# A change to a kernel

A Trainium2 kernel in raw Bass for eight cores. Each change is traced through the code before it is run; then its result is given, and at the end why.

## The inputs

From the reference program:

~~~python
kernel_name = 'mk_flamingo_gated_d1_seqx_r4_1bb2ea'
~~~

The reference program's inputs, by name, type and shape, before any split over the cores:

~~~text
x: float32 [4, 512, 256]
ctx_1024: float32 [4, 1601, 256]
g_xattn: float32 [1]
g_ffn: float32 [1]
L0_xattn_wq: float32 [256, 256]
L0_xattn_bq: float32 [256]
L0_xattn_wk: float32 [256, 256]
L0_xattn_bk: float32 [256]
L0_xattn_wv: float32 [256, 256]
L0_xattn_bv: float32 [256]
L0_xattn_wo: float32 [256, 256]
L0_xattn_bo: float32 [256]
L0_ffn_Wr: float32 [256, 8]
L0_ffn_br: float32 [8]
L0_ffn_W1: float32 [8, 256, 1024]
L0_ffn_b1: float32 [8, 1024]
L0_ffn_W2: float32 [8, 1024, 256]
L0_ffn_b2: float32 [8, 256]
~~~

## The kernel

This version passes the check below. Parts that the changes do not touch are left out, as marked.

~~~python
import concourse.bass as bass
from concourse import mybir
from contextlib import ExitStack
fp32 = mybir.dt.float32
f32r = mybir.dt.float32r
bf16 = mybir.dt.bfloat16
ALU = mybir.AluOpType
ACT = mybir.ActivationFunctionType
AX = mybir.AxisListType
NCORES = 8
H = 16
def flamingo_rows(nc, x, ctxT, wq, wk, wv, wo, cols, rows, ident_in, Wr, W1, W2, b2, out):
    S, D = x.shape
    T = ctxT.shape[1]
    E, F = W1.shape[0], W1.shape[2]
    DK = D // H
    KT = D // 128
    ST = S // 128
    FT = F // 128
    EPS = 1e-5
    THRESH = 1e-9
    TW = T + T % 2
    NCH = 4
    CHUNK = [0] + [TW - (NCH - 1 - c) * (TW // NCH // 2 * 2) for c in range(NCH)]
    CW = max(CHUNK[c + 1] - CHUNK[c] for c in range(NCH))
    HALF_AT = CHUNK[NCH // 2]
    TP = 128
    TN = -(-T // TP)
    KPARTS = (0, 0, 1)
    QPARTS = (0, 1, 0)
    NB = len(KPARTS)
    SLOTS = 4
    HR_ = DK * SLOTS
    MAX_HI, MAX_LO = NB, SLOTS + NB
    HG = 2
    NG = H // HG
    GP = 128 // (HG * DK)
    STRIP = 32
    VC = DK + 1
    PAR = 128 // (HG * STRIP)
    STEPS = -(-TN // PAR)
    PR = 4
    BK, BQ, BV, B1 = 0, KT, 2 * KT, 3 * KT
    NCOLS = 3 * KT + E * FT
    BO, BR, GX, GF = 0, D, D + E, D + E + 1
    NROWS = D + E + 2
    def tile_rows(n):
        return min(TP, T - n * TP)
    def step_tiles(step):
        return range(PAR * step, min(PAR * step + PAR, TN))
    def chunk(c):
        return slice(CHUNK[c], CHUNK[c + 1])
    def width(c):
        return CHUNK[c + 1] - CHUNK[c]
    def real_width(c):
        return min(CHUNK[c + 1], T) - CHUNK[c]
    with ExitStack() as es:
        def buf(stack, name, shape, dt=fp32):
            return stack.enter_context(nc.sbuf_tensor(name, shape, dt))
        sems = {}
        def S_(name):
            if name not in sems:
                sems[name] = es.enter_context(nc.semaphore(name))
            return sems[name]
        psum = es.enter_context(nc.psum_tensor("psum", [128, 8 * 512], fp32))
# ... lines 66 to 70 left out
        ident_r = buf(es, "ident_r", [128, 128], f32r)
# ... lines 72 to 124 left out
        NKEEP = 1
        HR = 4
        att = ExitStack()
        k_st = buf(att, "k_st", [128, NG, TW], f32r)
        q_st = buf(att, "q_st", [128, NG, S], f32r)
# ... lines 130 to 137 left out
        HEAD = [("k", 0, 0), ("k", 1, 0), ("x",), ("v", 0), ("q",), ("k", 0, 1), ("k", 0, 2), ("k", 0, 3), ("v", 1),
                ("k", 1, 1)]
        REST = [("k", 1, 2), ("v", 2), ("k", 1, 3), ("v", 3), ("v", 4), ("v", 5), ("v", 6)]
        JOBS = HEAD + REST
        NJ = len(JOBS)
        RING = 4
        job_at = {job: i for i, job in enumerate(JOBS)}
        LOWS = [job for job in JOBS if job[0] != "v"]
        low_at = {job: i for i, job in enumerate(LOWS)}
        def wait_low(eng, job):
            eng.wait_ge(S_("low_made"), low_at[job] + 1)
        def stack_k(eng, g, first, end, done):
            m, hp = divmod(g, GP)
            eng.wait_ge(S_("rows_set"), g + 2)
            for j in range(NB):
                eng.dma_start(k_st[j:128:SLOTS, g, CHUNK[first]:CHUNK[end]].bitcast(fp32),
                              kp[KPARTS[j]][hp:128:GP, m, CHUNK[first]:CHUNK[end]].bitcast(fp32))\
                   .then_inc(S_(done), 16)
        def stack_q(eng, m):
            eng.wait_ge(S_("rows_set"), 1)
            for j in range(NB):
                eng.dma_start(q_st[j:128:SLOTS, GP * m:GP * m + GP, :].bitcast(fp32),
                              qp[QPARTS[j]][:, m, :].bitcast(fp32))\
                   .then_inc(S_(f"q_in{m}"), 16)
        def wait_k(eng, g, c):
            eng.wait_ge(S_("k_in_first" if g == 0 and c < NCH // 2 else f"k_in{g}"), 16 * NB)
        def wait_q(eng, m):
            eng.wait_ge(S_(f"q_in{m}"), 16 * NB)
        def ring_bank(job):
            return bank[4 + job_at[job] % RING]
        UNITS = ST * NCH
        LEAD, TURN_AFTER = 4, 2
        def units(g, first, end):
            order = [(st, c) for c in range(NCH) for st in range(ST)]
            return [("unit", g, *u, i) for i, u in enumerate(order)][first:end] if g < NG else []
        def with_turn(g, more):
            return more + units(g + 1, 0, TURN_AFTER) + [("turn", g)] + units(g + 1, TURN_AFTER, LEAD)
        PRO = with_turn(0, units(0, 0, UNITS))
        PRO_STEPS, todo = [], list(REST)
        for i, item in enumerate(PRO):
            PRO_STEPS.append(("item", item))
            if (i % 2 == 1 or item == ("turn", 0)) and todo:
                PRO_STEPS.append(("job", todo.pop(0)))
        assert not todo
        LOW_LAG = 2
        PRO_READS, waiting = [], []
        for at, (kind, what) in enumerate(PRO_STEPS):
            if kind == "job" and what in low_at:
                waiting.append((at + LOW_LAG, what))
            if kind == "item":
                PRO_READS.append(what)
            while waiting and waiting[0][0] <= at:
                PRO_READS.append(("low", waiting.pop(0)[1]))
        assert not waiting
        ITEM_PLAN = ((1, 1), (0, 1), (0, 0), (1, 0), (1, 1), (1, 0), (1, 1))
        NORM_AT, TURNED_AT = 2, 5
        GK = NG // KT
        def group_items(g):
            queue = with_turn(g + 1, units(g + 1, LEAD, UNITS)) if g + 1 < NG else []
            steps = []
            for first, second in ITEM_PLAN:
                steps.append((queue[:first], queue[first:first + second]))
                queue = queue[first + second:]
            assert not queue
            if g:
                steps[NORM_AT][0].insert(0, ("output", g - 1))
                if g % GK == 0:
                    steps[TURNED_AT][1].append(("attn", g // GK - 1))
            return steps
        ITEMS = [group_items(g) for g in range(NG)]
        THROUGH = PRO + [item for steps in ITEMS for first, second in steps for item in first + second] \
            + [("output", NG - 1), ("attn", KT - 1)]
        pos_of = {item: i for i, item in enumerate(THROUGH)}
        LAST_OUTPUT = pos_of["output", NG - 1]
        def slot_of(item):
            return slot[0] if pos_of[item] >= LAST_OUTPUT else slot[pos_of[item] % 2]
        def score_bank(gs, h):
            return bank[4 + (HG * gs + h) % 3]
        def slot_needs(item):
            p = pos_of[item]
            return p if p >= LAST_OUTPUT else p - 1
        def ctx_lo(eng, c):
            eng.wait_ge(S_("c_hi"), c + 1)
            eng.tensor_tensor(cT_lo[:, :, chunk(c)], ctx_raw[:, :, chunk(c)], cT_hi[:, :, chunk(c)].bitcast(fp32),
                              ALU.subtract).then_inc(S_("c_lo_side" if c in C_SIDE else "c_lo"), 1)
        C_SIDE = (1, 2)
        def wait_ctx(eng, c):
            side = sum(b <= c for b in C_SIDE)
            if side:
                eng.wait_ge(S_("c_lo_side"), side)
            eng.wait_ge(S_("c_lo"), c + 1 - side)
        SPLIT_STEPS = 2
        def split_maxima(eng):
            return [
                lambda: eng.tensor_copy(mpad[:, :, :, MAX_HI], mx[:, :, :]),
                lambda: eng.tensor_tensor(mpad[:, :, :, MAX_LO], mx[:, :, :], mpad[:, :, :, MAX_HI].bitcast(fp32),
                                          ALU.subtract)]
        LAG_V = 1
        PV_AFTER = [[gs - LAG_V] if gs >= LAG_V else [] for gs in range(NG * STEPS)]
        PIECES = 8
        LO_PIECES = 4
        W_FIRST = 2
        LO_FIRST = NG - LO_PIECES
        NH = E * FT
        LAG = 3
        WARM_START, WARM_TURN, WARM_NORM, WARM_SPLIT = 80, 7, 32, 4
        ROUTE_AT = 4
        GATE_STEPS = 22
        ROOT_STEP = 11
        GATES_AT = 19
        ADD_AT = {max(GATES_AT + 5 + e, 0 if e < NKEEP else (e + 1) * FT + LAG + 1): e for e in range(E - 1)}
        def expert_out(e, i):
            return bank[(3, 1)[i]][:, 0:D] if e == E - 1 else bank[2 + e % 2][:, D * i:D * i + D]
        def hi_piece(e, q):
            dst = (w1 if q < PIECES // 2 else w2)[e % 2][0]
            src = (w1_raw if q < PIECES // 2 else w2_raw)[e % 2]
            n = KT * F // (PIECES // 2)
            o = q % (PIECES // 2) * n
            return [t.rearrange("p a b -> p (a b)")[:, o:o + n] for t in (dst, src)]
        def lo_part(e, q):
            dst, raw = hi_piece(e, q)
            n = KT * F // (PIECES // 2)
            o = q % (PIECES // 2) * n
            lo = (w1 if q < PIECES // 2 else w2)[e % 2][1].rearrange("p a b -> p (a b)")[:, o:o + n]
            return lo, raw, dst
        def wait_lo(eng, e, second):
            if e == 0:
                eng.wait_ge(S_("we_lo_first"), LO_PIECES if second else LO_PIECES // 2)
            else:
                eng.wait_ge(S_("we_lo"), (e - 1) * PIECES + (PIECES if second else PIECES // 2))
        def lo_piece(e, q):
            i = 0 if q < LO_PIECES // 2 else 1
            n = KT * F // (LO_PIECES // 2)
            o = q % (LO_PIECES // 2) * n
            return [t.rearrange("p a b -> p (a b)")[:, o:o + n]
                    for t in ((w1, w2)[i][e % 2][1], (w1_raw, w2_raw)[i][e % 2], (w1, w2)[i][e % 2][0])]
        with nc.Block() as block:
            @block.sync
            def _(eng):
                def load_chunk(c):
                    end = min(CHUNK[c + 1], T)
                    eng.dma_start(ctx_raw[:, :, CHUNK[c]:end],
                                  ctxT[:, CHUNK[c]:end].rearrange("(k p) t -> p k t", p=128))\
                       .then_inc(S_(f"ctx_in{c}"), 16)
                def load_w(n, w):
                    eng.dma_start(w_raw[n][:, :, :], w.rearrange("(k p) n -> p k n", p=128))\
                       .then_inc(S_(f"w{n}_in"), 16)
                def load_expert(e):
                    if e >= 2:
                        wait_lo(eng, e - 2, False)
                    eng.dma_start(w1_raw[e % 2][:, :, :], W1[e, :, :].rearrange("(k p) f -> p k f", p=128))\
                       .then_inc(S_(f"w1_in{e % 2}"), 16)
                    if e >= 2:
                        wait_lo(eng, e - 2, True)
                    eng.dma_start(w2_raw[e % 2][:, :, :], W2[e, :, :].rearrange("(f p) d -> p f d", p=128))\
                       .then_inc(S_(f"w2_in{e % 2}"), 16)
# ... lines 294 to 333 left out
            def _(eng):
# ... lines 335 to 344 left out
                def set_rows(g):
                    eng.memset(k_st[:, g, :].bitcast(fp32), -1.0).then_inc(S_("rows_set"), 1)
                eng.memset(q_st[:, :, :].bitcast(fp32), 0.0).then_inc(S_("rows_set"), 1)
                for g in range(2):
                    set_rows(g)
                eng.wait_ge(S_("half_made"), 1)
                def inverse_deviation(n):
                    eng.wait_ge(S_("var_made"), n + 1)
                    eng.tensor_tensor(rstd[:, :], vpe[:, :], neg_half[:, :], ALU.pow).then_inc(S_("rstd_made"), 1)
                def weight_lo(n):
                    eng.wait_ge(S_(f"w{n}_hi"), 1)
                    eng.tensor_tensor(w_lo[n][:, :, :], w_raw[n][:, :, :], w_hi[n][:, :, :].bitcast(fp32),
                                      ALU.subtract).then_inc(S_(f"w{n}_split"), 1)
# ... lines 358 to 360 left out
                eng.wait_ge(S_("ident_in"), 16)
                eng.tensor_copy(ident_r[:, :], ident[:, :]).then_inc(S_("ident_made"), 1)
                eng.tensor_tensor(fold[:, :], ident[:, 0:HG * STRIP], ident[:, HG * STRIP:128], ALU.add)\
                   .then_inc(S_("ident_made"), 1)
# ... lines 365 to 367 left out
                def expert_lo(e, q):
                    dst, raw, hi = lo_piece(e, q)
                    eng.wait_ge(S_("we_hi"), e * PIECES + (q + 1) * PIECES // LO_PIECES)
                    eng.tensor_tensor(dst, raw, hi.bitcast(fp32), ALU.subtract).then_inc(S_("we_lo_first"), 1)
# ... lines 372 to 383 left out
            def _(eng):
                def weight_hi(n):
                    eng.wait_ge(S_(f"w{n}_in"), 16)
                    eng.activation(w_hi[n][:, :, :], w_raw[n][:, :, :], ACT.Copy).then_inc(S_(f"w{n}_hi"), 1)
                def ctx_hi(c):
                    eng.wait_ge(S_(f"ctx_in{c}"), 16)
                    if c == NCH - 1:
                        eng.wait_ge(S_("pad_made"), 1)
                    eng.activation(cT_hi[:, :, chunk(c)], ctx_raw[:, :, chunk(c)], ACT.Copy).then_inc(S_("c_hi"), 1)
                def evacuate(job):
                    at = job_at[job]
                    src = ring_bank(job)
                    eng.wait_ge(S_("proj_made"), at + 1)
                    if job[0] == "x":
                        eng.activation(xT_hi[:, :, :].rearrange("p k s -> p (k s)"), src, ACT.Copy)\
                           .then_inc(S_("proj_read"), 1)
                    elif job[0] == "v":
                        tiles = range(2 * job[1], min(2 * job[1] + 2, TN))
                        r = tile_rows(tiles[-1])
                        eng.wait_ge(S_("v_init"), 1)
                        eng.activation(
                            v_sb[0:r, tiles[0]:tiles[-1] + 1, :, 0:DK].rearrange("p n h c -> p (n h) c"),
                            src[0:r, 0:D * len(tiles)].rearrange("p (n c) -> p n c", c=DK), ACT.Copy)\
                           .then_inc(S_("proj_read"), 1)
                    else:
                        if job[0] == "k":
                            _, m, c = job
                            places = [(0, width(c), kp[0][:, m, chunk(c)], BK + m)]
                        else:
                            places = [(S * m, S, qp[0][:, m, :], BQ + m) for m in range(KT)]
                        for o, w, dst, b in places:
                            last = eng.activation(dst, src[:, o:o + w], ACT.Identity, bias=cols_c[:, b:b + 1])
                        last.then_inc(S_("proj_read"), 1)
                ctx_hi(0)
                weight_hi("k")
                weight_hi("q")
                eng.wait_ge(S_("cols_in"), 16)
                evacuate(("k", 0, 0))
                weight_hi("v")
                evacuate(("k", 1, 0))
                ctx_hi(1)
                evacuate(("x",))
                ctx_hi(2)
                evacuate(("v", 0))
                ctx_hi(3)
                evacuate(("q",))
                for job in JOBS[job_at["k", 0, 1]:]:
                    evacuate(job)
                    if job == ("v", 2):
                        weight_hi("o")
                        eng.wait_ge(S_("late_in"), 48)
                        eng.activation(tg[:, :], rows_b[:, GX:GX + 2], ACT.Tanh).then_inc(S_("tanh_made"), 1)
                        eng.activation(wr_hi[:, :, :], wr_raw[:, :, :], ACT.Copy).then_inc(S_("wr_hi"), 1)
                def expert_hi(e, q):
                    dst, raw = hi_piece(e, q)
                    eng.wait_ge(S_(f"w{1 if q < PIECES // 2 else 2}_in{e % 2}"), (e // 2 + 1) * 16)
                    if e >= 2:
                        eng.wait_ge(S_("h_made" if q < PIECES // 2 else "y_made"), (e - 1) * FT)
                    eng.activation(dst, raw, ACT.Copy).then_inc(S_("we_hi"), 1)
                def copy_output(g):
                    eng.wait_ge(S_("pv_step"), (g + 1) * STEPS)
                    if g:
                        eng.wait_ge(S_("slot_made"), pos_of["output", g - 1] + 1)
                    eng.activation(o_sb[:, :], pv_acc[:, 0:S], ACT.Copy).then_inc(S_("o_copied"), 1)
                def attn_hi(k):
                    eng.wait_ge(S_("slot_made"), pos_of["attn", k] + 1)
                    eng.activation(aT_hi[:, k, :], slot_of(("attn", k))[:, 0:S], ACT.Identity,
                                   bias=cols_c[:, BV + k:BV + k + 1]).then_inc(S_("attn_hi"), 1)
                piece = 0
                for g in range(NG):
                    for step in range(STEPS):
                        gs = g * STEPS + step
                        eng.wait_ge(S_("scores_made"), gs + 1)
                        tiles = step_tiles(step)
                        r = tile_rows(tiles[0])
                        for h in range(HG):
                            eng.activation(prob[gs % PR][0:r, 0:len(tiles), h, :],
                                           score_bank(gs, h)[0:r, 0:S * len(tiles)]
                                           .rearrange("p (n s) -> p n s", s=S), ACT.Exp, scale=float(DK) ** -0.5)\
                               .then_inc(S_("exp_made"), 1)
                        for item in ITEMS[g][step][1]:
                            if item[0] == "attn":
                                attn_hi(item[1])
                        if g and step == LAG_V - 1:
                            copy_output(g - 1)
                        if g >= W_FIRST and step % 2 == 0 and piece < PIECES:
                            expert_hi(0, piece)
                            piece += 1
                copy_output(NG - 1)
                attn_hi(KT - 1)
                for k in range(KT):
                    eng.wait_ge(S_("y_turned"), k + 1)
                    eng.activation(xT_hi[:, k, :], bank[k][:, 0:S], ACT.Copy).then_inc(S_("y_hi"), 1)
                def keep(e):
                    eng.wait_ge(S_("y_made"), (e + 1) * FT)
                    eng.activation(y_keep[e][:, :, :].rearrange("p i d -> p (i d)"), bank[2 + e % 2], ACT.Copy)\
                       .then_inc(S_("y_kept"), 1)
                for j in range(NH):
# ... lines 482 to 492 left out
                    if e + 1 < E:
                        expert_hi(e + 1, f)
                    if f == LAG + 1 and 1 <= e <= NKEEP:
                        keep(e - 1)
            @block.vector
            def _(eng):
                def row_stats(n):
                    for i in range(ST):
                        last = eng.bn_stats(stats[:, i, :], x_sb[:, i, :])
                    last.then_inc(S_("bn_made"), 1)
                    eng.wait_ge(S_("bn_made"), n + 1)
                    for i in range(ST):
                        last = eng.bn_aggr(mv[:, i, :], stats[:, i, :])
                    last.then_inc(S_("stats_made"), 1)
                    eng.wait_ge(S_("stats_made"), n + 1)
                    eng.tensor_scalar(vpe[:, :], mv[:, :, 1], EPS, None, ALU.add).then_inc(S_("var_made"), 1)
                def normalise(n):
                    eng.wait_ge(S_("rstd_made"), n + 1)
                    for i in range(ST):
                        eng.tensor_scalar(xn[:, i, :], x_sb[:, i, :], mv[:, i, 0:1], rstd[:, i:i + 1],
                                          ALU.subtract, ALU.mult).then_inc(S_("xn_made"), 1)
                def low_part(job):
                    src = ring_bank(job)
                    eng.wait_ge(S_("proj_read"), job_at[job] + 1)
                    if job[0] == "x":
                        last = eng.tensor_tensor(xT_lo[:, :, :].rearrange("p k s -> p (k s)"), src,
                                                 xT_hi[:, :, :].rearrange("p k s -> p (k s)").bitcast(fp32),
                                                 ALU.subtract)
                    else:
# ... lines 522 to 526 left out
                        for o, w, dst, hi, b in places:
                            last = eng.scalar_tensor_tensor(dst, src[:, o:o + w], cols_c[:, b:b + 1],
                                                            hi.bitcast(fp32), ALU.add, ALU.subtract)
                    last.then_inc(S_("low_made"), 1)
                eng.memset(warm_bf[:, :], 0.0).then_inc(S_("warm_set"), 1)
# ... lines 532 to 542 left out
                eng.tensor_tensor(w_lo["v"][:, :, :], w_raw["v"][:, :, :], w_hi["v"][:, :, :].bitcast(fp32),
                                  ALU.subtract).then_inc(S_("wv_split"), 1)
                low_part(("k", 0, 0))
                low_part(("k", 1, 0))
                low_part(("x",))
                ctx_lo(eng, 3)
                for job in LOWS[low_at["q",]:]:
                    if job in HEAD:
                        low_part(job)
                def prepare_routes():
                    eng.wait_ge(S_("tanh_made"), 1)
                    eng.wait_ge(S_("wr_hi"), 1)
                    eng.tensor_tensor(wr_lo[:, :, :], wr_raw[:, :, :], wr_hi[:, :, :].bitcast(fp32), ALU.subtract)\
                       .then_inc(S_("wr_split"), 1)
                    eng.tensor_scalar(br_half[:, :], rows_b[:, BR:BR + E], 0.5, None, ALU.mult)\
                       .then_inc(S_("br_halved"), 1)
                def maximum(g, st, c, u):
                    item = ("unit", g, st, c, u)
                    eng.wait_ge(S_("slot_made"), pos_of[item] + 1)
                    if u == 0 and g >= 2:
                        eng.wait_ge(S_("mx_made"), g - 1)
                    eng.tensor_reduce(mx2[:, g % 2, st, :, c],
                                      slot_of(item).rearrange("p (h t) -> p h t", h=HG)[:, :, 0:real_width(c)],
                                      AX.X, ALU.max).then_inc(S_("slot_read"), 1)
                    if u == UNITS - 1:
                        eng.wait_ge(S_("slot_read"), pos_of[item] + 1)
                        if g > 1:
                            eng.wait_ge(S_("late_m_step"), (g - 1) * SPLIT_STEPS)
                        eng.tensor_reduce(mx[:, :, :], mx2[:, g % 2, :, :, :], AX.X, ALU.max).then_inc(S_("mx_made"), 1)
                    if g == 0 and u == UNITS - 1:
                        eng.wait_ge(S_("mx_made"), 1)
                        eng.wait_ge(S_("mpad_zero"), 1)
                        for i, step in enumerate(split_maxima(eng)):
                            step().then_inc(S_("m_step"), 1)
                            if i + 1 < SPLIT_STEPS:
                                eng.wait_ge(S_("m_step"), i + 1)
                def maxima_in(g):
                    item = ("turn", g)
                    eng.wait_ge(S_("slot_made"), pos_of[item] + 1)
                    eng.tensor_tensor(q_st[:, g, :], slot_of(item)[:, 0:S], q_st[:, g, :].bitcast(fp32), ALU.add)\
                       .then_inc(S_("slot_read"), 1)
                    if g == 0:
                        prepare_routes()
                def divide(g):
                    item = ("output", g)
                    eng.wait_ge(S_("slot_made"), pos_of[item] + 1)
                    turned = slot_of(item)[:, 0:ST * HG * STRIP].rearrange("p (i h c) -> p i h c", i=ST, h=HG)
                    eng.reciprocal(rec[:, :, :], turned[:, :, :, DK]).then_inc(S_("rec_made"), 1)
                    eng.wait_ge(S_("rec_made"), g + 1)
                    eng.tensor_tensor(
                        a_st[:, :, g * HG * DK:(g + 1) * HG * DK].rearrange("p i (h c) -> p i h c", h=HG),
                        turned[:, :, :, 0:DK],
                        rec[:, :, :].rearrange("p i (h a) -> p i h a", a=1).broadcast_to([128, ST, HG, DK]),
                        ALU.mult).then_inc(S_("slot_read"), 1)
                def attn_lo(k):
                    item = ("attn", k)
                    eng.wait_ge(S_("attn_hi"), k + 1)
                    eng.scalar_tensor_tensor(aT_lo[:, k, :], slot_of(item)[:, 0:S], cols_c[:, BV + k:BV + k + 1],
                                             aT_hi[:, k, :].bitcast(fp32), ALU.add, ALU.subtract)\
                       .then_inc(S_("slot_read"), 1)
                READ = dict(unit=maximum, turn=maxima_in, low=low_part, output=divide, attn=attn_lo)
                for kind, *more in PRO_READS + THROUGH[len(PRO):]:
                    if (kind, *more) == ("output", NG - 1):
                        eng.scalar_tensor_tensor(
                            xn[:, :, :], rows_b[:, BO:BO + D].rearrange("p (a d) -> p a d", a=1)
                            .broadcast_to([128, ST, D]), tg[:, 0:1], x_sb[:, :, :], ALU.mult, ALU.add)\
                           .then_inc(S_("residual_made"), 1)
                    READ[kind](*more)
                eng.wait_ge(S_("o_projected"), 1)
                eng.wait_ge(S_("residual_made"), 1)
                eng.scalar_tensor_tensor(x_sb[:, :, :].rearrange("p i d -> p (i d)"), bank[2], tg[:, 0:1],
                                         xn[:, :, :].rearrange("p i d -> p (i d)"), ALU.mult, ALU.add)\
                   .then_inc(S_("x2_made"), 1)
                eng.wait_ge(S_("x2_made"), 1)
                row_stats(1)
                normalise(1)
                for k in range(KT):
                    eng.wait_ge(S_("y_hi"), k + 1)
                    eng.tensor_tensor(xT_lo[:, k, :], bank[k][:, 0:S], xT_hi[:, k, :].bitcast(fp32), ALU.subtract)\
                       .then_inc(S_("y_lo"), 1)
                def expert_lo(e, q):
                    dst, raw, hi = lo_part(e, q)
                    eng.wait_ge(S_("we_hi"), e * PIECES + q + 1)
                    eng.tensor_tensor(dst, raw, hi.bitcast(fp32), ALU.subtract).then_inc(S_("we_lo"), 1)
                def hidden_parts(j):
# ... lines 628 to 636 left out
                    if j % 2:
                        eng.wait_ge(S_("h_hi_odd"), j // 2 + 1)
                    else:
                        eng.wait_ge(S_("h_hi_even"), j // 2 + 1)
                        eng.wait_ge(S_("relu_made"), j + 1)
# ... lines 642 to 645 left out
                def gate_steps():
# ... lines 647 to 650 left out
                    eng.scalar_tensor_tensor(xs[:, :, :], bank[1][:, 0:ST * E].rearrange("p (i e) -> p i e", i=ST), 0.5,
                                             br_half[:, :].rearrange("p (a e) -> p a e", a=1)
                                             .broadcast_to([128, ST, E]), ALU.mult, ALU.add).then_inc(step, 1)
                    yield
                    eng.wait_ge(step, 1)
                    for i in range(ST):
                        eng.max(ranked[:, i, :], xs[:, i, :]).then_inc(step, 1)
                    yield
                    eng.wait_ge(step, 3)
# ... lines 660 to 667 left out
                    eng.tensor_tensor_scan(sums[:, :, :, :].rearrange("p a i e -> p (a i e)"),
                                           carry[:, :, :, :].rearrange("p a i e -> p (a i e)"),
                                           powers[:, :, :, :].rearrange("p a i e -> p (a i e)"), 0.0,
                                           ALU.mult, ALU.add).then_inc(step, 1)
                    yield
                    eng.wait_ge(step, 6)
# ... lines 674 to 682 left out
                    eng.wait_ge(step, 9)
                    eng.tensor_scalar(zz[:, :, :], zz[:, :, :], 1.0, 0.0, ALU.add, ALU.max).then_inc(step, 1)
                    yield
                    eng.wait_ge(step, 10)
# ... lines 687 to 696 left out
                    eng.wait_ge(step, 13)
                    eng.tensor_reduce(tau[:, :, :], tau_k[:, :, :], AX.X, ALU.max).then_inc(step, 1)
                    yield
                    eng.wait_ge(step, 14)
                    eng.tensor_tensor(tau[:, :, :], tau[:, :, :], ranked[:, :, 0:1], ALU.add).then_inc(step, 1)
                    yield
                    eng.wait_ge(step, 15)
# ... lines 704 to 710 left out
                    eng.wait_ge(step, 17)
                    eng.tensor_reduce(total[:, :, :], z2[:, :, :], AX.X, ALU.add).then_inc(step, 1)
                    yield
                    eng.wait_ge(step, 18)
# ... lines 715 to 724 left out
                    eng.wait_ge(step, 21)
                    eng.tensor_scalar(gate[:, :, :], gate[:, :, :], tg[:, 1:2], None, ALU.mult).then_inc(step, 1)
                    yield
                gates_in_steps = gate_steps()
                def gates_on(j):
                    if j >= ROUTE_AT:
                        next(gates_in_steps, None)
                def copy_gates():
                    eng.wait_ge(S_("gates_turned"), 1)
                    eng.tensor_copy(gT[:, :], bank[1][0:E, 0:S]).then_inc(S_("gT_made"), 1)
                def bias_rows():
                    eng.wait_ge(S_("bias_made"), 1)
                    eng.tensor_tensor(x_sb[:, :, :].rearrange("p i d -> p (i d)"),
                                      x_sb[:, :, :].rearrange("p i d -> p (i d)"), bank[0], ALU.add)\
                       .then_inc(S_("x_added"), ST)
                def add_expert(e, i, src):
                    eng.wait_ge(S_("x_added"), ST * e + i + 1)
                    op = eng.scalar_tensor_tensor(x_sb[:, i, :], src, gate[:, i, e:e + 1], x_sb[:, i, :],
                                                  ALU.mult, ALU.add)
                    op.then_inc(S_("x_added"), 1)
                def add_kept(e):
                    eng.wait_ge(S_("y_kept"), e + 1)
                    for i in range(ST):
                        add_expert(e, i, y_keep[e][:, i, :])
                def add_rows(e):
                    eng.wait_ge(S_("y_made"), (e + 1) * FT)
                    for i in range(ST):
                        add_expert(e, i, expert_out(e, i))
# ... lines 753 to 773 left out
            def _(eng):
                def stay_warm(n, dst, rows):
                    for _ in range(n):
                        last = eng.matmul(dst[:, 0:rows.shape[1]], rows[:, 0:128], rows, start=True, stop=True)
                    return last
                def three(out_ap, lhs, rhs, clear=True):
                    n = 0
                    for k in range(KT):
                        for a, c in ((0, 0), (0, 1), (1, 0)):
                            op = eng.matmul(out_ap, lhs(a, k), rhs(c, k), start=(n == 0 and clear),
                                            stop=(n == 3 * KT - 1), skip_group_check=True)
                            n += 1
                    return op
                def project(job):
                    at = job_at[job]
                    dst = ring_bank(job)
                    if at >= RING:
                        eng.wait_ge(S_("proj_read"), at - RING + 1)
                        if JOBS[at - RING] in low_at:
                            wait_low(eng, JOBS[at - RING])
                    if job[0] == "k":
                        _, m, c = job
                        eng.wait_ge(S_("wk_split"), 1)
                        wait_ctx(eng, c)
                        last = three(dst[:, 0:width(c)],
                                     lambda a, k: (w_hi, w_lo)[a]["k"][:, k, 128 * m:128 * m + 128],
                                     lambda a, k: (cT_hi, cT_lo)[a][:, k, chunk(c)])
                    elif job[0] == "x":
                        eng.wait_ge(S_("ident_in"), 16)
                        for i in range(ST):
                            eng.wait_ge(S_("xn_made"), i + 1)
                            for k in range(KT):
                                last = eng.transpose(dst[:, S * k + 128 * i:S * k + 128 * i + 128],
                                                     xn[:, i, 128 * k:128 * k + 128], ident[:, :])
                    elif job[0] == "q":
                        eng.wait_ge(S_("wq_split"), 1)
                        wait_low(eng, ("x",))
                        for m in range(KT):
                            last = three(dst[:, S * m:S * m + S],
                                         lambda a, k: (w_hi, w_lo)[a]["q"][:, k, 128 * m:128 * m + 128],
                                         lambda a, k: (xT_hi, xT_lo)[a][:, k, :], clear=(m == 0))
                    else:
                        eng.wait_ge(S_("wv_split"), 1)
                        last_row = min(2 * TP * (job[1] + 1), TW)
                        wait_ctx(eng, next(c for c in range(NCH) if CHUNK[c + 1] >= last_row))
                        for t, n in enumerate(range(2 * job[1], min(2 * job[1] + 2, TN))):
                            r = tile_rows(n)
                            last = three(dst[0:r, D * t:D * t + D],
                                         lambda a, k: (cT_hi, cT_lo)[a][:, k, n * TP:n * TP + r],
                                         lambda a, k: (w_hi, w_lo)[a]["v"][:, k, :], clear=(t == 0))
                    last.then_inc(S_("proj_made"), 1)
                def wait_slot(item):
                    if slot_needs(item) > 0:
                        eng.wait_ge(S_("slot_read"), slot_needs(item))
                def max_unit(g, st, c, u):
                    item = ("unit", g, st, c, u)
                    if u == 0:
                        wait_q(eng, g // GP)
                    if u % (UNITS // 2) == 0:
                        wait_k(eng, g, c)
                    wait_slot(item)
                    for h in range(HG):
                        rows = slice(HR_ * h, HR_ * h + HR_)
                        last = eng.matmul(slot_of(item)[:, 512 * h:512 * h + width(c)],
                                          q_st[rows, g, 128 * st:128 * st + 128], k_st[rows, g, chunk(c)],
                                          start=True, stop=True)
                    last.then_inc(S_("slot_made"), 1)
                def turn_max(g):
                    item = ("turn", g)
                    eng.wait_ge(S_("ident_made"), 2)
                    if g == 0:
                        eng.wait_ge(S_("m_step"), SPLIT_STEPS)
                    else:
                        eng.wait_ge(S_("late_m_step"), g * SPLIT_STEPS)
                    wait_slot(item)
                    for i in range(ST):
                        last = eng.matmul(slot_of(item)[:, 128 * i:128 * i + 128],
                                          mpad[:, i, :, :].rearrange("p h r -> p (h r)"), ident_r[:, :],
                                          start=True, stop=True)
                    last.then_inc(S_("slot_made"), 1)
                def turn_output(g):
                    item = ("output", g)
                    eng.wait_ge(S_("o_copied"), g + 1)
                    wait_slot(item)
                    w = HG * STRIP
                    for i in range(ST):
                        last = eng.matmul(slot_of(item)[:, w * i:w * i + w], o_sb[:, 128 * i:128 * i + 128],
                                          fold[:, :], start=True, stop=True)
                    last.then_inc(S_("slot_made"), 1)
                def turn_attn(k):
                    item = ("attn", k)
                    eng.wait_ge(S_("slot_read"), pos_of["output", GK * k + GK - 1] + 1)
                    wait_slot(item)
                    for i in range(ST):
                        last = eng.transpose(slot_of(item)[:, 128 * i:128 * i + 128],
                                             a_st[:, i, 128 * k:128 * k + 128], ident[:, :])
                    last.then_inc(S_("slot_made"), 1)
                MAKE = dict(unit=max_unit, turn=turn_max, output=turn_output, attn=turn_attn)
                eng.wait_ge(S_("warm_set"), 1)
                stay_warm(WARM_START, bank[0], warm_bf[:, :])
                for job in HEAD:
                    project(job)
                for kind, what in PRO_STEPS:
                    if kind == "job":
                        project(what)
                    else:
                        MAKE[what[0]](*what[1:])
                def scores(gs):
                    g, step = divmod(gs, STEPS)
                    if gs:
                        eng.wait_ge(S_("exp_made"), HG * gs - 1)
                    for t, n in enumerate(step_tiles(step)):
                        for h in range(HG):
                            rows = slice(HR_ * h, HR_ * h + HR_)
                            last = eng.matmul(score_bank(gs, h)[0:tile_rows(n), S * t:S * t + S],
                                              k_st[rows, g, n * TP:n * TP + tile_rows(n)], q_st[rows, g, :],
                                              start=(t == 0), stop=True, skip_group_check=True)
                    last.then_inc(S_("scores_made"), 1)
                def weigh_v(gs):
                    g, step = divmod(gs, STEPS)
                    if step == 0 and g:
                        eng.wait_ge(S_("o_copied"), g)
                    eng.wait_ge(S_("exp_made"), HG * (gs + 1))
                    for n in step_tiles(step):
                        for h in range(HG):
                            o = STRIP * (HG * (n % PAR) + h)
                            last = eng.matmul(pv_acc[o:o + VC, 0:S], v_sb[0:tile_rows(n), n, g * HG + h, :],
                                              prob[gs % PR][0:tile_rows(n), n % PAR, h, :],
                                              start=(n < PAR), stop=(n >= TN - PAR))
                    last.then_inc(S_("pv_step"), 1)
                def out_project(k):
                    eng.wait_ge(S_("attn_hi"), k + 1)
                    for a, c in ((0, 0), (0, 1), (1, 0)):
                        if a == 1:
                            eng.wait_ge(S_("slot_read"), pos_of["attn", k] + 1)
                        for i in range(ST):
                            last = eng.matmul(bank[2][:, D * i:D * i + D],
                                              (aT_hi, aT_lo)[a][:, k, 128 * i:128 * i + 128],
                                              (wo_hi, wo_lo)[c][:, k, :],
                                              start=(k == 0 and i == 0 and (a, c) == (0, 0)),
                                              stop=(k == KT - 1 and a == 1), skip_group_check=True)
                    return last
                eng.wait_ge(S_("proj_read"), NJ)
                for gs in range(NG * STEPS):
                    g, step = divmod(gs, STEPS)
                    if step == 0:
                        eng.wait_ge(S_("slot_read"), pos_of["turn", g] + 1)
                    scores(gs)
                    for item in ITEMS[g][step][0]:
                        MAKE[item[0]](*item[1:])
                    for done in PV_AFTER[gs]:
                        weigh_v(done)
                    for item in ITEMS[g][step][1]:
                        MAKE[item[0]](*item[1:])
                eng.wait_ge(S_("slot_read"), LAST_OUTPUT)
                eng.wait_ge(S_("wo_split"), 1)
                for gs in range(sum(PV_AFTER, [])[-1] + 1, NG * STEPS):
                    weigh_v(gs)
                warm_rows = wo_hi[:, 0, :]
                turn_output(NG - 1)
                for k in range(KT - 1):
                    out_project(k)
                turn_attn(KT - 1)
                stay_warm(WARM_TURN, bank[3], warm_rows)
                out_project(KT - 1).then_inc(S_("o_projected"), 1)
                stay_warm(WARM_NORM, bank[3], warm_rows)
                for i in range(ST):
# ... lines 941 to 946 left out
                def hidden(j):
                    e, f = divmod(j, FT)
                    if f == 0:
                        wait_lo(eng, e, False)
                    if j >= 4:
                        eng.wait_ge(S_("relu_made"), j - 3)
                    passes = [(k, a, c) for c in range(2) for k in range(KT) for a in range(2 - c)]
                    for n, (k, a, c) in enumerate(passes):
                        if j == 0:
                            eng.wait_ge(S_("y_lo" if c else "y_hi"), k + 1)
                        last = eng.matmul(bank[4 + j % 4][:, 0:S], w1[e % 2][a][:, k, 128 * f:128 * f + 128],
                                          (xT_hi, xT_lo)[c][:, k, :], start=(n == 0), stop=(n == len(passes) - 1),
                                          skip_group_check=True)
                    last.then_inc(S_("h_made"), 1)
                def expert_rows(j):
                    e, f = divmod(j, FT)
                    if f == 0:
                        wait_lo(eng, e, True)
                        if e >= 2:
                            if e - 2 < NKEEP:
# ... lines 967 to 980 left out
                def route():
                    eng.wait_ge(S_("wr_split"), 1)
                    three(bank[0][0:E, 0:S], lambda a, k: (wr_hi, wr_lo)[a][:, k, :],
                          lambda a, k: (xT_hi, xT_lo)[a][:, k, :]).then_inc(S_("routed"), 1)
                def turn_logits():
                    eng.wait_ge(S_("logits_copied"), 1)
                    for i in range(ST):
                        last = eng.transpose(bank[1][:, E * i:E * i + E], gT[:, 128 * i:128 * i + 128],
                                             ident[0:E, 0:E])
                    last.then_inc(S_("logits_turned"), 1)
                def turn_gates():
                    eng.wait_ge(S_("gate_step"), GATE_STEPS)
                    for i in range(ST):
                        last = eng.transpose(bank[1][0:E, 128 * i:128 * i + 128], gate[:, i, :], ident[:, :])
                    last.then_inc(S_("gates_turned"), 1)
                def gated_bias():
                    eng.wait_ge(S_("gT_made"), 1)
                    for i in range(ST):
                        last = eng.matmul(bank[0][:, D * i:D * i + D], gT[:, 128 * i:128 * i + 128], b2_sb[:, :],
                                          start=(i == 0), stop=True, skip_group_check=True)
                    last.then_inc(S_("bias_made"), 1)
# ... lines 1002 to 1015 left out
def kernel(**inputs):
# ... lines 1017 to 1021 left out
    B, S, D = x.shape
    E, F = a["L0_ffn_b1"].shape
    DK = D // H
    PAIRS = 128 // DK // 2
    per_batch = NCORES // B
    rows_of = S // per_batch
    def across_heads(w):
        lead = w.shape[:-1]
        return np.moveaxis(w.reshape(*lead, D // 128, PAIRS, 2, DK), -3, -1).reshape(*lead, D)
    def columns(v):
        return v.reshape(-1, 128).T
# ... lines 1033 to 1049 left out
    args = {name[3:]: nc.dram_tensor(name, value.shape, mybir.dt.from_np(value.dtype), kind="ExternalInput").ap()
            for name, value in maps[0].items()}
    out = nc.dram_tensor("out", (rows_of, D), fp32, kind="ExternalOutput").ap()
# ... lines 1053 to 1057 left out
~~~

## The check

Each version is built for the chip and then run in the instruction-level simulator with its race detector on. The run must end, and the outputs must be finite and agree with the reference within bounds. A version can fail by a data race, a semaphore race, a deadlock, NaN or inf, wrong values, a read of memory that it has not written, or a refusal by the build. The simulator fills memory that was never written with NaN and refuses most reads of bytes that still belong to an earlier tile.

## Change 1, to the kernel above

~~~diff
--- before.py
+++ after.py
@@ -213,9 +213,14 @@
             return slot[0] if pos_of[item] >= LAST_OUTPUT else slot[pos_of[item] % 2]
         def score_bank(gs, h):
             return bank[4 + (HG * gs + h) % 3]
+        def reads(p):
+            return sum(item[0] != "turn" for item in THROUGH[:p])
         def slot_needs(item):
             p = pos_of[item]
-            return p if p >= LAST_OUTPUT else p - 1
+            return reads(p if p >= LAST_OUTPUT else p - 1)
+        def turn_there(item):
+            p = pos_of[item]
+            return THROUGH[p - 2][1] if 2 <= p < LAST_OUTPUT and THROUGH[p - 2][0] == "turn" else None
         def ctx_lo(eng, c):
             eng.wait_ge(S_("c_hi"), c + 1)
             eng.tensor_tensor(cT_lo[:, :, chunk(c)], ctx_raw[:, :, chunk(c)], cT_hi[:, :, chunk(c)].bitcast(fp32),
@@ -427,7 +432,14 @@
                 evacuate(("v", 0))
                 ctx_hi(3)
                 evacuate(("q",))
-                for job in JOBS[job_at["k", 0, 1]:]:
+                def maxima_in(g):
+                    eng.wait_ge(S_("slot_made"), pos_of["turn", g] + 1)
+                    eng.activation(q_st[:, g, :], slot_of(("turn", g))[:, 0:S], ACT.Copy).then_inc(S_("q_added"), 1)
+                later = [what for _, what in PRO_STEPS if what in job_at or what == ("turn", 0)]
+                for job in JOBS[job_at["k", 0, 1]:len(HEAD)] + later:
+                    if job == ("turn", 0):
+                        maxima_in(0)
+                        continue
                     evacuate(job)
                     if job == ("v", 2):
                         weight_hi("o")
@@ -461,9 +473,11 @@
                                            score_bank(gs, h)[0:r, 0:S * len(tiles)]
                                            .rearrange("p (n s) -> p n s", s=S), ACT.Exp, scale=float(DK) ** -0.5)\
                                .then_inc(S_("exp_made"), 1)
-                        for item in ITEMS[g][step][1]:
+                        for item in ITEMS[g][step][0] + ITEMS[g][step][1]:
                             if item[0] == "attn":
                                 attn_hi(item[1])
+                            if item[0] == "turn":
+                                maxima_in(item[1])
                         if g and step == LAG_V - 1:
                             copy_output(g - 1)
                         if g >= W_FIRST and step % 2 == 0 and piece < PIECES:
@@ -565,7 +579,7 @@
                                       slot_of(item).rearrange("p (h t) -> p h t", h=HG)[:, :, 0:real_width(c)],
                                       AX.X, ALU.max).then_inc(S_("slot_read"), 1)
                     if u == UNITS - 1:
-                        eng.wait_ge(S_("slot_read"), pos_of[item] + 1)
+                        eng.wait_ge(S_("slot_read"), reads(pos_of[item] + 1))
                         if g > 1:
                             eng.wait_ge(S_("late_m_step"), (g - 1) * SPLIT_STEPS)
                         eng.tensor_reduce(mx[:, :, :], mx2[:, g % 2, :, :, :], AX.X, ALU.max).then_inc(S_("mx_made"), 1)
@@ -576,13 +590,6 @@
                             step().then_inc(S_("m_step"), 1)
                             if i + 1 < SPLIT_STEPS:
                                 eng.wait_ge(S_("m_step"), i + 1)
-                def maxima_in(g):
-                    item = ("turn", g)
-                    eng.wait_ge(S_("slot_made"), pos_of[item] + 1)
-                    eng.tensor_tensor(q_st[:, g, :], slot_of(item)[:, 0:S], q_st[:, g, :].bitcast(fp32), ALU.add)\
-                       .then_inc(S_("slot_read"), 1)
-                    if g == 0:
-                        prepare_routes()
                 def divide(g):
                     item = ("output", g)
                     eng.wait_ge(S_("slot_made"), pos_of[item] + 1)
@@ -600,14 +607,17 @@
                     eng.scalar_tensor_tensor(aT_lo[:, k, :], slot_of(item)[:, 0:S], cols_c[:, BV + k:BV + k + 1],
                                              aT_hi[:, k, :].bitcast(fp32), ALU.add, ALU.subtract)\
                        .then_inc(S_("slot_read"), 1)
-                READ = dict(unit=maximum, turn=maxima_in, low=low_part, output=divide, attn=attn_lo)
+                READ = dict(unit=maximum, low=low_part, output=divide, attn=attn_lo)
                 for kind, *more in PRO_READS + THROUGH[len(PRO):]:
                     if (kind, *more) == ("output", NG - 1):
                         eng.scalar_tensor_tensor(
                             xn[:, :, :], rows_b[:, BO:BO + D].rearrange("p (a d) -> p a d", a=1)
                             .broadcast_to([128, ST, D]), tg[:, 0:1], x_sb[:, :, :], ALU.mult, ALU.add)\
                            .then_inc(S_("residual_made"), 1)
-                    READ[kind](*more)
+                    if kind != "turn":
+                        READ[kind](*more)
+                    elif more == [0]:
+                        prepare_routes()
                 eng.wait_ge(S_("o_projected"), 1)
                 eng.wait_ge(S_("residual_made"), 1)
                 eng.scalar_tensor_tensor(x_sb[:, :, :].rearrange("p i d -> p (i d)"), bank[2], tg[:, 0:1],
@@ -825,6 +835,8 @@
                 def wait_slot(item):
                     if slot_needs(item) > 0:
                         eng.wait_ge(S_("slot_read"), slot_needs(item))
+                    if turn_there(item) is not None:
+                        eng.wait_ge(S_("q_added"), turn_there(item) + 1)
                 def max_unit(g, st, c, u):
                     item = ("unit", g, st, c, u)
                     if u == 0:
@@ -841,15 +853,17 @@
                 def turn_max(g):
                     item = ("turn", g)
                     eng.wait_ge(S_("ident_made"), 2)
+                    wait_slot(item)
+                    eng.matmul(slot_of(item)[:, 0:S], ident_r[:, :], q_st[:, g, :], start=True, stop=False,
+                               skip_group_check=True)
                     if g == 0:
                         eng.wait_ge(S_("m_step"), SPLIT_STEPS)
                     else:
                         eng.wait_ge(S_("late_m_step"), g * SPLIT_STEPS)
-                    wait_slot(item)
                     for i in range(ST):
                         last = eng.matmul(slot_of(item)[:, 128 * i:128 * i + 128],
                                           mpad[:, i, :, :].rearrange("p h r -> p (h r)"), ident_r[:, :],
-                                          start=True, stop=True)
+                                          start=False, stop=True, skip_group_check=True)
                     last.then_inc(S_("slot_made"), 1)
                 def turn_output(g):
                     item = ("output", g)
@@ -862,7 +876,7 @@
                     last.then_inc(S_("slot_made"), 1)
                 def turn_attn(k):
                     item = ("attn", k)
-                    eng.wait_ge(S_("slot_read"), pos_of["output", GK * k + GK - 1] + 1)
+                    eng.wait_ge(S_("slot_read"), reads(pos_of["output", GK * k + GK - 1] + 1))
                     wait_slot(item)
                     for i in range(ST):
                         last = eng.transpose(slot_of(item)[:, 128 * i:128 * i + 128],
@@ -905,7 +919,7 @@
                     eng.wait_ge(S_("attn_hi"), k + 1)
                     for a, c in ((0, 0), (0, 1), (1, 0)):
                         if a == 1:
-                            eng.wait_ge(S_("slot_read"), pos_of["attn", k] + 1)
+                            eng.wait_ge(S_("slot_read"), reads(pos_of["attn", k] + 1))
                         for i in range(ST):
                             last = eng.matmul(bank[2][:, D * i:D * i + D],
                                               (aT_hi, aT_lo)[a][:, k, 128 * i:128 * i + 128],
@@ -917,7 +931,7 @@
                 for gs in range(NG * STEPS):
                     g, step = divmod(gs, STEPS)
                     if step == 0:
-                        eng.wait_ge(S_("slot_read"), pos_of["turn", g] + 1)
+                        eng.wait_ge(S_("q_added"), g + 1)
                     scores(gs)
                     for item in ITEMS[g][step][0]:
                         MAKE[item[0]](*item[1:])
@@ -925,7 +939,7 @@
                         weigh_v(done)
                     for item in ITEMS[g][step][1]:
                         MAKE[item[0]](*item[1:])
-                eng.wait_ge(S_("slot_read"), LAST_OUTPUT)
+                eng.wait_ge(S_("slot_read"), reads(LAST_OUTPUT))
                 eng.wait_ge(S_("wo_split"), 1)
                 for gs in range(sum(PV_AFTER, [])[-1] + 1, NG * STEPS):
                     weigh_v(gs)
~~~

### Trace

1. Hunks in order.
 - `reads(p)`, `slot_needs` and `turn_there`: the `slot_read` counts now leave out turns.
 - Scalar prologue: new `maxima_in` copies the turn's slot into `q_st[:, g, :]` and increments the new `q_added`; `later` interleaves turn 0 with the REST jobs.
 - Scalar main loop: handles turn items from both item lists.
 - `maximum`: its `slot_read` wait is rescaled.
 - Vector `maxima_in` is removed; the READ loop skips turns and keeps `prepare_routes` at turn 0.
 - `wait_slot`: gains a `q_added` wait.
 - `turn_max`: an identity matmul of `q_st` comes first, then the `mpad` matmuls accumulate.
 - `turn_attn`, `out_project` and the `LAST_OUTPUT` wait are rescaled; the group start waits on `q_added`.

2. Shapes. `bank[2]` holds ST blocks of D columns and is viewed as the whole `x_sb`, and `GP` with `HR_` fixes HG·HR_ = 128. This fits D = 256, ST = 2, S = 256, KT = 2, DK = 16, NG = 8, GP = 4, UNITS = 8, GK = 4. PRO is 8 units, 2 units, turn 0 at position 10, then 2 units: 13 items. Group 0 adds 9 (13–21), groups 1–3 add 10 each (22–51), group 4 adds 11 (52–62), group 5 adds 10 (63–72), group 6 adds 6 (73–78), and output 6 is 79. `LAST_OUTPUT` is 80 and attn 1 is 81.

3. Does the accumulated PSUM value equal the old sum? The first matmul is `ident_r` as stationary with `q_st[:, g, :]` moving, K = 128, 256 columns, `start=True, stop=False`. It writes columns 0:256 in one bank and sets their written bits. Each `mpad` matmul then covers 128 of these columns with `start=False`, so it adds. The Trainium skill's PSUM page states that a matmul without `first_mm` accumulates where the bit is set. A second `start=True` at i = 1 would have cleared the bank's bits, but none remains. The q rows fill partitions 0, 1, 2 mod 4, and `mpad` fills rows 3 and 7 of each head, where `q_st` was memset to 0. Each sum therefore has one nonzero addend, already held as f32r. The final ScalarE output is the same f32r buffer as before. Values agree.

4. Are the new operands ready? `ident_r` is covered by `ident_made >= 2`, still ahead of the matmul. `q_st[:, g]` comes from DMA; every unit of g precedes turn g on the tensor queue, and u = 0 ran `wait_q(eng, g // GP)`. The f32r matmul operands match the dtype that the units already feed. ScalarE reads PSUM and writes SBUF, which is legal.

5. Could ScalarE overwrite `q_st` while TensorE still reads it? ScalarE waits `slot_made >= pos_of["turn", g] + 1`; that increment is on the turn's last matmul, and matmuls finish in program order, so the units of g and the identity matmul are done. For the later reader, `scores`, the group start waits `q_added >= g + 1`. Both directions are ordered.

6. Slot reuse. Below `LAST_OUTPUT`, item p writes the slot of p−2. `reads(p - 1)` counts the vector-read items in 0..p−2, and the vector queue reads in THROUGH order with one `slot_read` increment for each.
 - First: p = 10 waits reads(9) = 9. p = 12 waits reads(11) = 10 plus `turn_there` = 0, so `q_added >= 1`; `is not None` accepts group 0.
 - Middle: turn 5 is 59 and attn 0 is 60. Item 61 waits reads(60) and `q_added >= 6`.
 - Last: turn 7 is 78, slot 0. Output 7 at 80 forces slot 0 and `turn_there` returns None, so is ScalarE's read of turn 7 unguarded? The tensor queue passed `q_added >= 8` at step 0 of group 7, ahead of `turn_output(7)`. That wait covers it.

7. ScalarE order in the prologue. PRO_STEPS places jobs after items 1, 3, 5, 7 and 9, then v5 after turn 0, and v6 after item 11. `later` gives k12, v2, k13, v3, v4, turn 0, v5, v6, and all seven REST jobs survive. Can it cycle? TensorE turn 0 needs nine slot reads and `m_step >= 2`. The vector queue does the split inside unit 7's `maximum`, and the low parts it meets before turn 0 need k12 and k13 evacuated, which ScalarE does before v4. `prepare_routes` needs `tanh_made` and `wr_hi`, issued after v2. No cycle.

8. Main loop. Group g's queue of nine puts turn g+1 in step 5's first list; in group 6, turn 7 is in step 4's first list. TensorE issues `scores(gs)`, then the turn, then `weigh_v(gs-1)`, then the second list. ScalarE does both exps of gs, then waits for the turn. That turn needs earlier units and `late_m_step`, not anything later on ScalarE. The next `scores(gs+1)` needs exps already issued. Where turn 5 and attn 0 share step 5, ScalarE takes turn then attn, as TensorE does. This order holds.

9. What did the removed vector reads guarantee elsewhere? The old group-0 wait on turn 0's `slot_read` also proved that the vector low parts had left the ring banks before `scores` wrote banks 4–6. Now `q_added >= 1` counts a ScalarE copy, not a vector read. Does another wait prove this for them? Low jobs k11 (9), k12 (10) and k13 (12) use banks 5, 6 and 4. Jobs 13, 14 and 16 reuse those banks, and `project` calls `wait_low` for JOBS[9], JOBS[10] and JOBS[12]. ScalarE reads are closed by `proj_read >= NJ`. The low parts are closed by the ring.

10. Other rescaled waits. Unit u = 7 waits `reads(pos+1)`, including its own increment, so all `mx2` columns are written. `turn_attn(0)` waits through output 3 at 55. `out_project` with a = 1 counts attn k itself. The end waits reads(80) and bank 2 is then free: turns in slot 1 were already covered by `q_added >= 8`. `q_added` has one incrementing queue; `slot_read` likewise remains vector-only in the printed lines.

11. `mpad` reuse. The Pool lines that make the later splits (372 to 383) are left out, so their wait on the previous turn is not visible. In the printed code `slot_made` still counts turns exactly as before and is raised after the `mpad` matmuls. The added identity matmul is ahead of the split wait and reads no `mpad`.

12. Weighing. No printed line leaves an unordered access, unmet count or altered value. The riskiest new access is ScalarE's read of the turn slot against the next writer two items on, closed by `eng.wait_ge(S_("q_added"), turn_there(item) + 1)` and, at output 7, by the group-start wait. A remaining risk is an unseen `slot_read` count. The forecast is that the version will pass.

Verdict before the run: it passes the check (chance of passing: 86 in 100).

### Result

The version deadlocked.

~~~text
DeadlockException: Deadlock detected!
simulate(): machine quiescent with 27 timeline(s) still parked — deadlock:
  core 0 I-1003: parked on SemWait { wait: SyncWait { sync_type: semaphore, id: 157, ant_name: Some("slot_made"), wait_mode: sem_ge_imm, wait_value: Some(1), wait_reg: None }, receive_overhead_ns: 7 }
  core 0 I-1917: parked on SemWait { wait: SyncWait { sync_type: semaphore, id: 180, ant_name: Some("slot_read"), wait_mode: sem_ge_imm, wait_value: Some(73), wait_reg: None }, receive_overhead_ns: 29 }
[cut]
~~~

## Trying a fix

The cut message shows two parked waits on core 0. I-1003 waits for `slot_made` 1, which is the vector engine's `maximum` for unit 0. I-1917 waits for `slot_read` 73, and that is the tensor queue at `wait_slot` of the same unit. Unit 0 has p = 0, so the new `slot_needs` calls `reads(-1)`. `THROUGH[:-1]` is no empty prefix: it drops only the last of 82 items, leaving 81, of which 8 are turns, hence 73. Before the change -1 failed the test `> 0` and no wait was issued. The vector engine cannot raise `slot_read` until unit 0 raises `slot_made`, so each waits for the other. A repair must make a negative prefix count zero. Clamping inside `reads` serves every caller; the other printed calls pass p of at least 0, and `turn_there` already guards with `2 <= p`.

~~~diff
--- before.py
+++ after.py
@@ -215,5 +215,5 @@
             return bank[4 + (HG * gs + h) % 3]
         def reads(p):
-            return sum(item[0] != "turn" for item in THROUGH[:p])
+            return sum(item[0] != "turn" for item in THROUGH[:max(p, 0)])
         def slot_needs(item):
             p = pos_of[item]
~~~

With the clamp, units 0 and 1 need zero reads and issue no `slot_read` wait, as before the change; all other counts stay as they are. The vector engine then gets `slot_made` 1. The patch adds no access and no semaphore. The risk is a second fault that the early stop hid, likely a left-out Pool wait that still counts turns in `slot_read` or relied on one. The printed waits balance, so passing is the likelier outcome. Chance of passing: 85 in 100.

The patched version passed the check.

The pass confirms that the clamp ends the deadlock, and that no second fault shows in this check. It cures the fault: units 0 and 1 again start without a `slot_read` wait, and no overlap or part of the change is given up. The forecast's left-out Pool wait was a guess, and no such fault appeared. The printed code shows no other place to mend. The patched version was not run on a chip.

## Why change 1 failed

The rule is Python's, and the printed `THROUGH[:p]` falls under it: a negative slice end counts back from the end of the list, so a prefix length just below zero is, in a long list, a long prefix and not an empty one. What protected the first unit before the change was the guard `if slot_needs(item) > 0`, which discarded the plain difference. A chip would hang too, since the Trainium skill's debugging page lists unsatisfiable semaphore waits as a cause of hangs.

The trace in hindsight. Step 6 went wrong. Its "First: p = 10 waits reads(9) = 9" is not the first trip; items 0 and 1 were never put through `slot_needs`. It was assumed that `reads(p - 1)` "counts the vector-read items in 0..p−2" for every p, although at p = 0 that range is empty while the slice is not. The printed diff shows the old expression `p - 1` moving inside `THROUGH[:p]`, under an unchanged guard. Evaluating p = 0 with the trace's own positions would have shown the excessive count before any run.

Step 7's "No cycle" is false for the same reason: TensorE stops at unit 0, before turn 0 is reached. Step 12's claim that no printed line leaves an "unmet count" is false too, and its remaining risk pointed at an unseen count when the printed one was at fault. The item positions in step 2 recount correctly.

To carry over. When a semaphore count computed by subtraction becomes a list-slice bound, evaluate it for the first item: a negative value that a `> 0` guard used to drop can turn into nearly the whole count.
